# A change to a kernel

A Trainium2 kernel in raw Bass. Each change is traced through the code before it is run; then its result is given, and at the end why.

## The inputs

From the reference program:

~~~python
kernel_name = 'mk_xattn_seq_d2_seqx_r8_74cde1'
~~~

The reference program's inputs, by name, type and shape:

~~~text
x: float32 [16, 128, 256]
ctx_2048: float32 [16, 128, 256]
mask_1x1xSxS2_fc1: float32 [1, 1, 128, 128]
mask_Bx1xSxS2_ff1: float32 [16, 1, 128, 128]
L0_xattn_ln1_s: float32 [256]
L0_xattn_ln1_b: float32 [256]
L0_xattn_w_qkv: float32 [256, 768]
L0_xattn_b_qkv: float32 [768]
L0_xattn_w_ao: float32 [256, 256]
L0_xattn_b_ao: float32 [256]
L0_xattn_ln2_s: float32 [256]
L0_xattn_ln2_b: float32 [256]
L0_xattn_w_q: float32 [256, 256]
L0_xattn_b_q: float32 [256]
L0_xattn_w_kv: float32 [256, 512]
L0_xattn_b_kv: float32 [512]
L0_xattn_w_co: float32 [256, 256]
L0_xattn_b_co: float32 [256]
L0_xattn_ln3_s: float32 [256]
L0_xattn_ln3_b: float32 [256]
L0_xattn_w1: float32 [256, 1024]
L0_xattn_b1: float32 [1024]
L0_xattn_w2: float32 [1024, 256]
L0_xattn_b2: float32 [256]
L1_xattn_ln1_w: float32 [256]
L1_xattn_ln1_b: float32 [256]
L1_xattn_ln2_w: float32 [256]
L1_xattn_ln2_b: float32 [256]
L1_xattn_maa_x: float32 [256]
L1_xattn_maa_w1: float32 [256, 160]
L1_xattn_maa_w2: float32 [5, 32, 256]
L1_xattn_maa_stack: float32 [5, 256]
L1_xattn_time_decay: float32 [256]
L1_xattn_decay_w1: float32 [256, 64]
L1_xattn_decay_w2: float32 [64, 256]
L1_xattn_faaaa: float32 [32, 8]
L1_xattn_Wr: float32 [256, 256]
L1_xattn_Wk: float32 [256, 256]
L1_xattn_Wv: float32 [256, 256]
L1_xattn_Wg: float32 [256, 256]
L1_xattn_Wo: float32 [256, 256]
L1_xattn_gn_w: float32 [256]
L1_xattn_gn_b: float32 [256]
L1_xattn_ffn_maa_k: float32 [256]
L1_xattn_ffn_maa_r: float32 [256]
L1_xattn_ffn_Wk: float32 [256, 256]
L1_xattn_ffn_Wr: float32 [256, 256]
L1_xattn_ffn_Wv: float32 [256, 256]
~~~

## The kernel

This version passes the check below. Parts that the changes do not touch are left out, as marked.

~~~python
from contextlib import ExitStack
import numpy as np
import concourse.bass as bass
from concourse import mybir
F32 = mybir.dt.float32
I32 = mybir.dt.int32
ALU = mybir.AluOpType
ACT = mybir.ActivationFunctionType
AX_X = mybir.AxisListType.X
B, T, C = 16, 128, 256
P = 128
CT = C // P
NH, HD = 16, 16
RH, RS = 32, 8
F = 4 * C
FT = F // P
MIX, ME = 5, 32
# ... lines 18 to 24 stand in the diff
           ("o", CT * C), ("fk", CT * C), ("fr", CT * C), ("fv", CT * C)]
W_AT, W_END = {}, 0
for _name, _n in WEIGHTS:
    W_AT[_name] = W_END
    W_END += _n
W_CUT1, W_CUT2 = W_AT["w1"], W_AT["o"]
COLS = [("ln1_s", 2), ("ln1_b", 2), ("bq0", 2), ("bk0", 2), ("ln2_s", 2), ("ln2_b", 2), ("bq1", 2), ("bk1", 2),
        ("ln3_s", 2), ("ln3_b", 2), ("b1", 8), ("r1_w", 2), ("r1_b", 2), ("maa_x", 2), ("stack", 10), ("td", 2),
        ("u", 2), ("r2_w", 2), ("r2_b", 2), ("fmk", 2), ("fmr", 2)]
C_AT, C_END = {}, 0
for _name, _n in COLS:
    C_AT[_name] = C_END
    C_END += _n
ROWS = ["bv0", "ao", "bv1", "co", "b2", "gn_w", "gn_b"]
K_ID, K_SEL, K_PAR, K_POW, K_END = 0, P, P + 32, P + 34, P + 35
MIX_TURNS = [(1, 4), (0, 3), (2,)]
SP_ORDER = [
    ("b_vstore", 0, 4), ("b_vspread", 0, 4), ("b_wspread", 0, 4), ("d_store", 0, 6), ("a_load", 0, 0)]
PE_ORDER = [
    ("a_prob_turn", (1, 1), 2), ("b_turn", 1, 3), ("d_keyrec", 0, 5), ("d_keyrec", 1, 5), ("a_prob_turn", (1, 2), 2),
    ("a_prob_turn", (1, 3), 2), ("b_low1", 0, 3), ("a_pv", 1, 2), ("d_val", 0, 5), ("a_scores", 0, 1),
    ("b_low2", 0, 3), ("a_enc_turn", 0, 1), ("a_out", 1, 2), ("d_own", 0, 4), ("b_low2", 2, 3), ("d_read", 0, 4),
    ("a_prob_turn", (0, 0), 1), ("a_val", 1, 1), ("b_decay1", 0, 3), ("d_oturn", 0, 4), ("b_keyrec", 0, 3),
    ("b_keyrec", 1, 3), ("a_prob_turn", (0, 1), 1), ("a_key", 1, 1), ("b_valgate", 0, 3), ("a_prob_turn", (0, 2), 1),
    ("b_valgate", 1, 3), ("a_prob_turn", (0, 3), 1), ("d_yturn", 0, 4), ("b_decay2", 0, 3), ("a_pv", 0, 1),
    ("d_out", 0, 4), ("b_turn", 0, 2), ("a_out", 0, 1), ("b_mlp1", 0, 2), ("b_mlp1", 1, 2), ("a_turn", 1, 1),
# ... lines 51 to 70 stand in the diff
    ("a_exps", (0, 1, 0), 1), ("d_ocopy", 0, 4), ("a_exps", (0, 1, 1), 1), ("a_prob_copy", (0, 0), 1),
    ("a_exps", (0, 2, 0), 1), ("a_exps", (0, 2, 1), 1), ("d_squares", 0, 4), ("b_keyrec", 0, 3),
# ... lines 73 to 93 stand in the diff
    with ExitStack() as ctx:
        def sb(name, shape):
            return ctx.enter_context(nc.sbuf_tensor(name, [P, *shape], F32))
        def pb(name, shape):
            return ctx.enter_context(nc.psum_tensor(name, [P, *shape], F32))
        X = sb("X", [B, C])
        MASK = sb("MASK", [B + 1, T])
        MADD = sb("MADD", [3, T])
        S0 = sb("S0", [B, CT, RS])
        PREV = sb("PREV", [B, CT, 2])
        W = sb("W", [W_END])
# ... lines 105 to 107 left out
        CST = sb("CST", [K_END])
        KB = sb("KB", [2, 2, CT])
        GNC = sb("GNC", [2, CT])
        A_ST, A_MV, A_RS = sb("A_ST", [6]), sb("A_MV", [2]), sb("A_RS", [1])
        A_N = sb("A_N", [C])
# ... lines 113 to 118 left out
        SC = sb("SC", [GRP, GH, T])
        NMX, SUM, RINV = sb("NMX", [NH]), sb("SUM", [2, NH]), sb("RINV", [2, NH])
        RW, RB = sb("RW", [C]), sb("RB", [CT, T])
        PT = sb("PT", [GRP, GH, T])
        CTX = sb("CTX", [CT, T])
# ... lines 124 to 130 stand in the diff
        DT, DW, EW = sb("DT", [T]), sb("DW", [CT, T]), sb("EW", [CT, T])
        WD1, MW = sb("WD1", [CT, P]), sb("MW", [C])
# ... lines 133 to 146 left out
        D_ST, D_MV, D_RS = sb("D_ST", [6]), sb("D_MV", [2]), sb("D_RS", [1])
        D_N = sb("D_N", [C])
# ... lines 149 to 153 left out
        PS_B = pb("PS_B", [2, 512])
        PS_D = pb("PS_D", [512])
        def sem(name):
            return ctx.enter_context(nc.semaphore(name))
# ... lines 158 to 161 left out
        a_rstd = sem("a_rstd")
        a_nrm = sem("a_nrm")
        a_lnps = sem("a_lnps")
# ... lines 165 to 174 left out
        a_q = sem("a_q")
        a_score = sem("a_score")
        a_masked = sem("a_masked")
        a_less = sem("a_less")
        a_added = sem("a_added")
        a_max = sem("a_max")
        a_exp = sem("a_exp")
        a_inv = sem("a_inv")
        a_wide = sem("a_wide")
        a_rb = sem("a_rb")
# ... lines 185 to 193 left out
        b_rstd = sem("b_rstd")
        b_nrm = sem("b_nrm")
        b_lnps = sem("b_lnps")
# ... lines 197 to 206 stand in the diff
        b_first = sem("b_first")
        b_sx = sem("b_sx")
# ... lines 209 to 254 left out
        d_rstd = sem("d_rstd")
        d_nrm = sem("d_nrm")
        d_lnps = sem("d_lnps")
# ... lines 258 to 274 left out
        in_wb = sem("in_wb")
        in_mw = sem("in_mw")
# ... lines 277 to 283 stand in the diff
        set_bvt = sem("set_bvt")
        set_bo = sem("set_bo")
# ... lines 286 to 288 left out
        set_self = sem("set_self")
        stored = sem("stored")
        IN_FIRST, IN_WQ, IN_ROWS, IN_WA, IN_REST, IN_STATES, IN_WB, IN_WD = (16 * n for n in (3, 1, 2, 1, 2, 2, 1, 1))
# ... lines 292 to 298 stand in the diff
            at = W_AT[name] + kt * n
            return W[:, at + lo:at + hi]
        def col(name, k=0, n=1):
            return COL[:, C_AT[name] + k:C_AT[name] + k + n]
        def row(name):
            return ROW[:, ROWS.index(name), :]
        def over_tokens(ap, n, m=T):
            return ap.unsqueeze(2).to_broadcast([P, n, m])
        def over_heads(ap):
            return ap.unsqueeze(1).to_broadcast([P, GH, T])
# ... lines 309 to 311 left out
            return ap.rearrange("p (t n) -> p t n", t=CT)
        def run(pieces, order, i):
            for name, arg, lag in order:
                if 0 <= i - lag < B:
                    pieces[name](i - lag, arg)
        def later(b, a=0):
            return b > 0 or a > 0
        def named(*functions):
            return {f.__name__: f for f in functions}
        block = ctx.enter_context(nc.Block())
        @block.sync
        def _(sp):
            sp.dma_start(X[:, 0, :], x[0]).then_inc(in_first, 16)
            sp.dma_start(CST[:, :], consts).then_inc(in_first, 16)
            sp.dma_start(CRAW[0:C_END, :], cols).then_inc(in_first, 16)
            sp.dma_start(W[:, 0:W_AT["ao"]], weights[:, 0:W_AT["ao"]]).then_inc(in_wq, 16)
            sp.dma_start(ROW[:, :, :], rows.unsqueeze(0).to_broadcast([P, len(ROWS), C])).then_inc(in_rows, 16)
            sp.dma_start(MASK[:, B, :], mask_self).then_inc(in_rows, 16)
            sp.dma_start(W[:, W_AT["ao"]:W_CUT1], weights[:, W_AT["ao"]:W_CUT1]).then_inc(in_wa, 16)
            sp.dma_start(ENC[:, :], enc[0]).then_inc(in_enc, 16)
            sp.dma_start(MASK[:, 0:B, :], mask_cross.rearrange("b q k -> q b k")).then_inc(in_rest, 16)
            sp.dma_start(X[:, 1:B, :], x[1:B].rearrange("b s c -> s b c")).then_inc(in_rest, 16)
            sp.dma_start(W[:, W_CUT1:W_CUT2], weights[:, W_CUT1:W_CUT2]).then_inc(in_wb, 16)
            for k, i in enumerate((3, 4)):
                sp.dma_start(MW[k * ME:(k + 1) * ME, :],
                             weights[i * ME % P:i * ME % P + ME, W_AT["maa2"] + i * C:W_AT["maa2"] + (i + 1) * C])\
                  .then_inc(in_mw, 16)
            flat = enc[:, 2:2 + RS, :].rearrange("b s c -> b (s c)")
            with nc.allow_non_contiguous_dma(reason="32-byte pieces of the first states"):
# ... lines 341 to 344 left out
            sp.dma_start(W[:, W_CUT2:W_END], weights[:, W_CUT2:W_END]).then_inc(in_wd, 16)
            def d_store(b, _):
                sp.wait_ge(d_fin, b + 1)
                sp.dma_start(out[b], X[:, b, :]).then_inc(stored, 16)
# ... lines 349 to 367 left out
            pieces = named(a_load, b_vstore, b_vspread, b_wspread, d_store)
# ... lines 369 to 372 left out
        def _(pe):
# ... lines 374 to 390 left out
            def a_enc_turn(b, _):
                pe.wait_ge(in_enc, 16 * b + 16)
                pe.wait_ge(a_masked, 8 * b + 1)
                turn(turns, ENC).then_inc(a_encps, 1)
            def a_turn(b, a):
                pe.wait_ge(a_nrm, 2 * b + a + 1)
                if a:
                    pe.wait_ge(a_enc, b + 1)
                elif later(b):
                    pe.wait_ge(a_masked, 8 * b - 3)
                turn(turns, A_N).then_inc(a_lnps, 1)
            def a_val(b, a):
                pe.wait_ge(a_masked, max(8 * b + 4 * a - 2, 0))
# ... lines 404 to 413 left out
            def a_key(b, a):
                pe.wait_ge(a_masked, max(8 * b + 4 * a - 1, 0))
# ... lines 416 to 423 left out
            def a_query(b, a):
# ... lines 425 to 427 left out
                pe.wait_ge(a_masked, 8 * b + 4 * a)
# ... lines 429 to 438 left out
            def a_scores(b, a):
# ... lines 440 to 442 left out
                for t in range(CT):
                    for g in range(GRP):
                        at = slice(32 * g, 32 * g + 32)
# ... lines 446 to 449 left out
                if not later(b, a):
# ... lines 451 to 453 left out
                    to_tokens(PS_D[:, C:2 * C], "co", C, 0, BVT[:, 1]).then_inc(set_bo, 1)
# ... lines 455 to 464 left out
            def a_pv(b, a):
                pe.wait_ge(a_pt, 8 * b + 4 * a + 4)
                for t in range(CT):
                    for par in range(2):
                        for g in range(GRP):
                            last = pe.matmul(PS_T[32 * g:32 * g + 32, t * T:(t + 1) * T],
                                             VP[:, GRP * t + g, par, :], PT[:, g, 2 * t + par, :],
# ... lines 472 to 474 left out
            def a_out(b, a):
                pe.wait_ge(a_ctx, 2 * b + a + 1)
                if not later(b, a):
                    pe.wait_ge(in_wa, IN_WA)
                to_tokens(PS_T[:, C:2 * C], "co" if a else "ao", C, 0, CTX).then_inc(a_ops, 1)
            def b_turn(b, k):
                pe.wait_ge(b_nrm, 2 * b + k + 1)
# ... lines 482 to 485 left out
                turn(PS_B[:, 0, 0:C], B_N).then_inc(b_lnps, 1)
            def b_mlp1(b, k):
                if not later(b, k):
                    pe.wait_ge(in_wb, IN_WB)
                if k == 0:
# ... lines 491 to 498 stand in the diff
                                     start=(kt == 0), stop=(kt == FT - 1))
                if k:
                    last.then_inc(b_dnps, 1)
            def b_low1(b, _):
                pe.wait_ge(b_xx, b + 1)
                for m, lo in enumerate((0, 3 * ME)):
                    for kt in range(CT):
                        last = pe.matmul(PS_B[:, 1, m * T:(m + 1) * T], w("maa1", kt, C, lo, lo + P), XX[:, kt, :],
                                         start=(kt == 0), stop=(kt == CT - 1))
                last.then_inc(b_m1ps, 1)
            def b_low2(b, n):
                if n == 0:
                    pe.wait_ge(b_mt, b + 1)
                    if not later(b):
                        pe.wait_ge(in_mw, 32)
                    for t in range(CT):
                        for m in range(CT):
                            for bank, at in ((0, ME), (1, 0)):
                                by = MW[:, m * P:(m + 1) * P] if t else w("maa2", 1 - bank, C, m * P, (m + 1) * P)
                                last = pe.matmul(PS_B[:, bank, t * C + m * T:t * C + (m + 1) * T], by[at:at + ME],
                                                 MT[at:at + ME, t, :], start=True, stop=True)
                else:
                    pe.wait_ge(b_mix, 3 * b + 1)
                    for m in range(CT):
                        last = pe.matmul(PS_B[:, 0, m * T:(m + 1) * T], w("maa2", 2, C, m * P, (m + 1) * P), MT[:, 0, :],
                                         start=True, stop=True)
                last.then_inc(b_m2ps, 1)
            def b_decay1(b, _):
# ... lines 527 to 534 left out
            def b_keyrec(b, k):
                if k:
                    to_channels(PS_B[:, 0, C:2 * C], "r", C, 0, MX[:, 3]).then_inc(b_krps, 1)
# ... lines 538 to 541 left out
            def b_decay2(b, _):
# ... lines 543 to 547 left out
            def b_valgate(b, k):
                if k:
                    to_channels(PS_B[:, 0, C:2 * C], "g", C, 0, MX[:, 4]).then_inc(b_vgps, 1)
# ... lines 551 to 570 left out
            def d_read(b, _):
                pe.wait_ge(d_cv, b + 1)
                pe.wait_ge(d_rs, 2 * b + 2)
                for t in range(CT):
                    for half in range(2):
                        at = 32 * (2 * t + half)
# ... lines 577 to 593 left out
            def d_turn(b, _):
                pe.wait_ge(d_nrm, b + 1)
                turn(PS_D[:, 0:C], D_N).then_inc(d_lnps, 1)
# ... lines 597 to 608 left out
            pieces = named(a_enc_turn, a_turn, a_val, a_key, a_query, a_scores, a_prob_turn, a_pv,
# ... lines 610 to 612 left out
            for i in range(B + LAG):
                run(pieces, PE_ORDER, i)
        @block.vector
        def _(dve):
# ... lines 617 to 622 left out
            for a in range(2):
                for par in range(2):
                    last = dve.tensor_scalar(KB[:, a, par, :], col(f"bk{a}", 0, 2), CST[:, K_PAR + par:K_PAR + par + 1],
                                             None, ALU.mult)
            last.then_inc(set_dve, 1)
            def row_stats(b, stat, ST):
                dve.bn_stats(ST[:, :], X[:, b, :]).then_inc(stat, 1)
            def moments(n, stat, var, ST, MV):
                dve.wait_ge(stat, n + 1)
                dve.bn_aggr(MV[:, :], ST[:, :]).then_inc(var, 1)
            def a_stats(b, a):
# ... lines 634 to 637 left out
                dve.wait_ge(a_var, 2 * b + a)
                row_stats(b, a_stat, A_ST)
# ... lines 640 to 645 stand in the diff
                    .then_inc(a_q, 1)
            def a_mask(b, arg):
                a, g = arg
                dve.wait_ge(a_score, 8 * b + 4 * a + g + 1)
                if not later(b, a) and g == 0:
                    dve.wait_ge(in_rows, IN_ROWS)
                if later(b, a):
                    dve.wait_ge(a_turned, 8 * b + 4 * a + g - 3)
                if not later(b) and a and g == 0:
                    dve.wait_ge(in_rest, IN_REST)
                mask = MASK[:, b, :] if a else MASK[:, B, :]
                dve.tensor_tensor(SC[:, g], PS_S[:, g], over_heads(mask), ALU.mult).then_inc(a_masked, 1)
                if not later(b, a) and g == 0:
                    dve.wait_ge(set_bo, 1)
# ... lines 660 to 665 stand in the diff
                dve.tensor_reduce(NMX[:, GH * g:GH * g + GH], SC[:, g], AX_X, ALU.max, negate=True)\
                    .then_inc(a_max, 1)
            def a_inverse(b, a):
                dve.wait_ge(a_exp, 8 * b + 4 * a + 4)
                dve.wait_ge(a_wide, max(2 * b + a - 1, 0))
                dve.reciprocal(RINV[:, a], SUM[:, a]).then_inc(a_inv, 1)
            def a_context(b, a):
                dve.wait_ge(a_rb, 2 * b + a + 1)
                dve.wait_ge(a_ops, 2 * b + a)
                dve.tensor_tensor(CTX[:, :, :], tiles(PS_T[:, 0:C]), RB[:, :, :], ALU.mult).then_inc(a_ctx, 1)
            def a_sum(b, a):
                dve.wait_ge(a_ops, 2 * b + a + 1)
                dve.wait_ge(a_bias, 2 * b + a + 1)
                dve.tensor_tensor(X[:, b, :], PS_T[:, C:2 * C], X[:, b, :], ALU.add).then_inc(a_res, 1)
            def b_stats(b, k):
# ... lines 681 to 684 left out
                dve.wait_ge(b_var, 2 * b + k)
                row_stats(b, b_stat, B_ST)
# ... lines 687 to 707 stand in the diff
                dve.tensor_tensor(X[:, b, :], PS_B[:, 1, 0:C], X[:, b, :], ALU.add).then_inc(b_res, 1)
            def b_mixed(b, _):
                dve.wait_ge(b_sx, b + 1)
                for t in range(CT):
                    last = dve.scalar_tensor_tensor(XX[:, t, :], SX[:, t, :], col("maa_x", t), XN[:, t, 1:T + 1],
                                                    ALU.mult, ALU.add)
                last.then_inc(b_xx, 1)
            def b_streams(b, n):
                dve.wait_ge(b_m2ps, 2 * b + (2 if n == 2 else 1))
                for k, i in enumerate(MIX_TURNS[n]):
                    for t in range(CT):
                        at = k * C + t * T
                        last = dve.scalar_tensor_tensor(MX[:, i, t, :], PS_B[:, n % 2, at:at + T], col("stack", 2 * i + t),
                                                        SX[:, t, :], ALU.add, ALU.mult)
                last.then_inc(b_mix, 1)
            def b_gate(b, _):
                dve.wait_ge(b_tg, b + 1)
                dve.wait_ge(d_yt, b)
                dve.scalar_tensor_tensor(G[:, :], TG[:, :], 1.0, PS_B[:, 0, C:2 * C], ALU.add, ALU.mult)\
                    .then_inc(b_g, 1)
            def d_outer(b, t):
# ... lines 729 to 733 left out
                dve.tensor_tensor(AJ[:, t, :, 1:T], V8[:, t, :, 0:T - 1], k, ALU.mult).then_inc(d_a, 1)
# ... lines 735 to 742 left out
            def d_ruk(b, _):
# ... lines 744 to 748 left out
            def d_rstate(b, _):
                dve.wait_ge(d_s, 2 * b + 1)
                r = KR[:, 1, 0, :].unsqueeze(1).to_broadcast([P, RS, T])
                dve.tensor_tensor(SS[:, 0], SS[:, 0], r, ALU.mult).then_inc(d_rs, 1)
# ... lines 753 to 764 left out
            def d_output(b, _):
# ... lines 766 to 774 left out
            def d_means(b, _):
                dve.wait_ge(d_o, b + 1)
                dve.tensor_reduce(GM[:, :], heads(O[:, :]), AX_X, ALU.add).then_inc(d_m, 1)
            def d_centre(b, _):
                dve.wait_ge(d_m, b + 1)
                dve.scalar_tensor_tensor(heads(O[:, :]), over_tokens(GM[:, :], RH, RS), -1.0 / RS, heads(O[:, :]),
                                         ALU.mult, ALU.add).then_inc(d_cen, 1)
            def d_spread(b, _):
                dve.wait_ge(d_sq, b + 1)
                dve.tensor_reduce(GV[:, :], heads(OQ[:, :]), AX_X, ALU.add).then_inc(d_v, 1)
            def d_guess(b, step):
                if step == 0:
                    dve.wait_ge(d_v, b + 1)
                    dve.tensor_scalar(GE[:, :], GV[:, :], 1.0 / RS, EPS, ALU.mult, ALU.add).then_inc(d_gr, 1)
# ... lines 789 to 792 left out
                else:
                    dve.wait_ge(d_gr, 12 * b + 2)
                    dve.tensor_scalar(GY[:, :].bitcast(I32), GT[:, :].bitcast(I32), -1.0, float(0x5F3759DF),
                                      ALU.mult, ALU.add).then_inc(d_gr, 1)
            def d_newton(b, arg):
# ... lines 798 to 802 left out
                elif step == 1:
                    dve.tensor_tensor(GT[:, :], GT[:, :], GY[:, :], ALU.mult).then_inc(d_gr, 1)
                else:
                    dve.scalar_tensor_tensor(GY[:, :], GT[:, :], 1.5, GY[:, :], ALU.add, ALU.mult)\
                        .then_inc(d_gr, 1)
            def d_gated(b, _):
# ... lines 809 to 811 left out
                dve.scalar_tensor_tensor(YT[:, :, :], YA[:, :, :], 0.5, tiles(G[:, :]), ALU.mult, ALU.mult)\
                    .then_inc(d_yt, 1)
            def d_sum(b, _):
                dve.wait_ge(d_wops, b + 1)
                dve.tensor_tensor(X[:, b, :], PS_D[:, 0:C], X[:, b, :], ALU.add).then_inc(d_res, 1)
            def d_stats(b, _):
# ... lines 818 to 820 left out
            def d_moments(b, _):
                dve.wait_ge(d_nrm, b)
                moments(b, d_stat, d_var, D_ST, D_MV)
            def d_mixed(b, k):
                dve.wait_ge(d_sx, b + 1)
                dst, name = ((XK, "fmk"), (XR, "fmr"))[k]
                for t in range(CT):
                    last = dve.scalar_tensor_tensor(dst[:, t, :], SM[:, t, :], col(name, t), XM[:, t, 1:T + 1],
                                                    ALU.mult, ALU.add)
                last.then_inc(d_xkr, 1)
            def d_mixing(b, _):
# ... lines 832 to 839 stand in the diff
            for i in range(B + LAG):
                run(pieces, DVE_ORDER, i)
        @block.scalar
        def _(act):
            act.wait_ge(in_first, IN_FIRST)
            act.wait_ge(set_dve, 3)
            def turned(dst, src, s, bias):
                for t in range(CT):
                    last = act.activation(dst[:, t, :], src[:, t * T:(t + 1) * T], ACT.Identity,
                                          bias=col(bias, t), scale=col(s, t))
# ... lines 850 to 854 left out
            def a_scale(b, a):
                act.wait_ge(a_lnps, 2 * b + a + 1)
# ... lines 857 to 864 left out
            def a_key(b, arg):
                a, par = arg
                act.wait_ge(a_kps, 2 * b + a + 1)
                for t in range(CT):
                    last = act.activation(KP[:, par, t, :], keys[:, t * T:(t + 1) * T], ACT.Identity,
                                          bias=KB[:, a, par, t:t + 1], scale=CST[:, K_PAR + par:K_PAR + par + 1])
# ... lines 871 to 875 left out
            def a_exps(b, arg):
# ... lines 877 to 880 left out
                for j in range(half * GH // 2, (half + 1) * GH // 2):
                    h, k = GH * g + j, NH // 2 * (j // 2) + 2 * g + j % 2
                    last = act.activation(SC[:, g, j, :], SC[:, g, j, :], ACT.Exp, bias=NMX[:, h:h + 1],
# ... lines 884 to 886 left out
            def a_prob_copy(b, arg):
                a, g = arg
# ... lines 889 to 891 left out
            def a_widen(b, a):
                act.wait_ge(a_inv, 2 * b + a + 1)
                act.wait_ge(a_pvps, 2 * b + a)
                act.activation(RW[:, :].rearrange("p (h d) -> p h d", d=HD), over_tokens(RINV[:, a], NH, HD), ACT.Copy)\
# ... lines 896 to 900 left out
            def b_scale(b, k):
                act.wait_ge(b_lnps, 2 * b + k + 1)
                if k:
                    act.wait_ge(b_xx, b)
                    act.wait_ge(b_mx, 3 * b)
# ... lines 906 to 920 stand in the diff
            def b_decay1(b, _):
                act.wait_ge(b_d1ps, b + 1)
                act.activation(DT[:, :], PS_B[:, 1, 0:T], ACT.Tanh).then_inc(b_dt, 1)
            def b_keyrec(b, _):
# ... lines 925 to 927 left out
                act.activation(KR[:, :, :, :].rearrange("p a t n -> p (a t n)"), PS_B[:, 0, :], ACT.Copy)\
                    .then_inc(b_kr, 1)
            def b_decay2(b, _):
                act.wait_ge(b_d2ps, b + 1)
                for t in range(CT):
                    last = act.activation(DW[:, t, :], PS_B[:, 1, t * T:t * T + T], ACT.Exp, bias=col("td", t))
                last.then_inc(b_wd, 1)
            def b_decays(b, _):
                act.wait_ge(b_wd, b + 1)
                act.wait_ge(b_w8, 32 * b)
                act.activation(EW[:, :, 1:T], DW[:, :, 0:T - 1], ACT.Exp, scale=-1.0).then_inc(b_ew, 1)
            def b_values(b, _):
# ... lines 940 to 942 left out
                act.activation(VC[:, :, :], tiles(PS_B[:, 0, 0:C]), ACT.Copy).then_inc(b_v, 1)
            def b_gatetanh(b, _):
                act.wait_ge(b_vgps, b + 1)
                act.wait_ge(b_g, b)
                act.activation(TG[:, :], PS_B[:, 0, C:2 * C], ACT.Tanh, scale=0.5).then_inc(b_tg, 1)
# ... lines 948 to 954 left out
            def d_squares(b, _):
                act.wait_ge(d_cen, b + 1)
                act.activation(OQ[:, :], O[:, :], ACT.Square).then_inc(d_sq, 1)
            def d_relu2(b, _):
                act.wait_ge(d_relu, b + 1)
                act.activation(KK[:, :, :], RL[:, :, :], ACT.Square).then_inc(d_kk, 1)
            def d_affine(b, _):
                act.wait_ge(d_yps, b + 1)
                act.wait_ge(d_yt, b)
                for t in range(CT):
                    last = act.activation(YA[:, t, :], PS_D[:, t * T:(t + 1) * T], ACT.Identity,
                                          bias=GNC[:, 1, t:t + 1], scale=GNC[:, 0, t:t + 1])
                last.then_inc(d_ya, 1)
            def d_scale(b, _):
                act.wait_ge(d_lnps, b + 1)
                act.wait_ge(d_xkr, 2 * b)
                turned(XM[:, :, 1:T + 1], PS_D[:, 0:C], "r2_w", "r2_b").then_inc(d_ln, 1)
            def d_keyrec(b, _):
                act.wait_ge(d_krps, b + 1)
                act.wait_ge(d_fin, b)
# ... lines 975 to 981 stand in the diff
        @block.gpsimd
        def _(pool):
            pool.wait_ge(in_first, IN_FIRST)
            def inverse_root(n, eps, MV, RS_):
# ... lines 986 to 1005 stand in the diff
            def a_addbias(b, a):
                pool.wait_ge(a_nrm, 2 * b + a + 1)
                if not later(b, a):
                    pool.wait_ge(set_rows, 1)
                pool.tensor_tensor(X[:, b, :], X[:, b, :], row("co" if a else "ao"), ALU.add).then_inc(a_bias, 1)
            def a_before(b, _):
                pool.wait_ge(a_enc, b + 1)
                pool.tensor_copy(PREV[:, b, :, :], A_ET[:, :, 0:2]).then_inc(a_prev, 1)
            def a_lessmask(b, _):
                if not later(b):
                    pool.wait_ge(in_rest, IN_REST)
                pool.wait_ge(a_added, max(8 * b - 8, 0))
                pool.tensor_scalar(MADD[:, b % 2, :], MASK[:, b, :], 1.0, 10000.0, ALU.subtract, ALU.mult)\
                    .then_inc(a_less, 1)
            def a_addmask(b, arg):
                a, g = arg
                if not later(b, a) and g == 0:
                    pool.wait_ge(in_rows, IN_ROWS)
                    pool.tensor_scalar(MADD[:, 2, :], MASK[:, B, :], -1.0, 1.0, ALU.mult, ALU.add)\
                        .then_inc(set_self, 1)
                    pool.wait_ge(set_self, 1)
                    pool.tensor_scalar(MADD[:, 2, :], MADD[:, 2, :], -10000.0, 0.0, ALU.mult, ALU.add)\
                        .then_inc(set_self, 1)
                    pool.wait_ge(set_self, 2)
                if a and g == 0:
                    pool.wait_ge(a_less, b + 1)
                pool.wait_ge(a_masked, 8 * b + 4 * a + g + 1)
                if a:
                    pool.tensor_tensor(SC[:, g], SC[:, g], over_heads(MADD[:, b % 2, :]), ALU.add).then_inc(a_added, 1)
                else:
                    pool.tensor_tensor(SC[:, g], SC[:, g], over_heads(MADD[:, 2, :]), ALU.add).then_inc(a_added, 1)
            def b_root(b, k):
                pool.wait_ge(b_var, 2 * b + k + 1)
# ... lines 1039 to 1046 stand in the diff
            def b_addbias(b, _):
                pool.wait_ge(b_nrm, 2 * b + 1)
                pool.tensor_tensor(X[:, b, :], X[:, b, :], row("b2"), ALU.add).then_inc(b_bias, 1)
# ... lines 1050 to 1052 left out
            def b_shift(b, _):
# ... lines 1054 to 1056 left out
                pool.tensor_tensor(SX[:, :, :], XN[:, :, 0:T], XN[:, :, 1:T + 1], ALU.subtract).then_inc(b_sx, 1)
            def d_shift(b, _):
# ... lines 1059 to 1061 left out
                pool.tensor_tensor(SM[:, :, :], XM[:, :, 0:T], XM[:, :, 1:T + 1], ALU.subtract).then_inc(d_sx, 1)
            def b_addnorm(b, n):
                pool.wait_ge(b_mix, 3 * b + n + 1)
                for i in MIX_TURNS[n]:
                    last = pool.tensor_tensor(MX[:, i], MX[:, i], XN[:, :, 1:T + 1], ALU.add)
                last.then_inc(b_mx, 1)
            def d_first_states(b, _):
                if not later(b):
# ... lines 1070 to 1072 left out
            def d_rstate(b, _):
                pool.wait_ge(d_s, 2 * b + 2)
                r = KR[:, 1, 1, :].unsqueeze(1).to_broadcast([P, RS, T])
                pool.tensor_tensor(SS[:, 1], SS[:, 1], r, ALU.mult).then_inc(d_rs, 1)
            def d_norm(b, _):
                pool.wait_ge(d_gr, 12 * b + 12)
                pool.tensor_tensor(heads(O[:, :]), heads(O[:, :]), over_tokens(GY[:, :], RH, RS), ALU.mult)\
                    .then_inc(d_n, 1)
            def d_root(b, _):
                pool.wait_ge(d_var, b + 1)
                inverse_root(b, d_eps, D_MV, D_RS).then_inc(d_rstd, 1)
            def d_before(b, _):
                if not later(b):
                    pool.wait_ge(in_wd, IN_WD)
                    fv = W[:, W_AT["fv"]:W_AT["fv"] + CT * C]
                    pool.tensor_scalar(fv, fv, 0.5, 0.0, ALU.mult, ALU.add).then_inc(set_fv, 1)
                pool.wait_ge(d_sx, b)
                pool.tensor_copy(XM[:, :, 0:1], PREV[:, b, :, 0:1]).then_inc(d_first, 1)
# ... lines 1091 to 1097 stand in the diff
def kernel(**inputs):
    import concourse.bacc as _bacc
# ... lines 1100 to 1108 left out
    def padded(m, shape, at=0):
        out = np.zeros(shape, m.dtype)
        out[at:at + m.shape[0], :m.shape[1]] = m
        return out
    parts = {
        "qkv": packed(l0("w_qkv")), "ao": packed(l0("w_ao")), "q": packed(l0("w_q")), "kv": packed(l0("w_kv")),
        "co": packed(l0("w_co")), "w1": packed(l0("w1")), "w2": packed(l0("w2")),
# ... lines 1116 to 1151 left out
~~~

## The check

Each version is built for the chip and then run in the instruction-level simulator with its race detector on. The run must end, and the outputs must be finite and agree with the reference within bounds. A version can fail by a data race, a semaphore race, a deadlock, NaN or inf, wrong values, a read of memory that it has not written, or a refusal by the build. The simulator fills memory that was never written with NaN and refuses most reads of bytes that still belong to an earlier tile.

## Change 1, to the kernel above

~~~diff
--- before.py
+++ after.py
@@ -18,7 +18,6 @@
 DE = 64
 GRP, GH = 4, 4
 EPS = 1e-5
-GELU_C, GELU_A = 0.7978845608028654, 0.044715
 WEIGHTS = [("qkv", CT * 3 * C), ("ao", CT * C), ("q", CT * C), ("kv", CT * 2 * C), ("co", CT * C),
            ("w1", CT * F), ("w2", FT * C), ("maa1", CT * C), ("maa2", MIX * C), ("dec1", CT * DE), ("dec2", C),
            ("r", CT * C), ("k", CT * C), ("v", CT * C), ("g", CT * C),
@@ -51,20 +50,19 @@
     ("d_turn", 0, 4), ("a_query", 1, 1), ("a_scores", 1, 1), ("b_mlp2", 0, 2), ("a_turn", 0, 0), ("b_mlp2", 1, 2),
     ("a_val", 0, 0), ("a_prob_turn", (1, 0), 1), ("a_key", 0, 0), ("a_query", 0, 0)]
 DVE_ORDER = [
-    ("b_moments", 1, 3), ("a_maxima", (1, 3), 2), ("d_outer", 1, 4), ("a_query", 0, 1), ("d_mixed", 0, 5),
+    ("b_moments", 1, 3), ("b_normal", 1, 3), ("a_addmask", (1, 3), 2), ("a_maxima", (1, 3), 2), ("d_outer", 1, 4), ("a_query", 0, 1), ("d_mixed", 0, 5),
     ("d_mixed", 1, 5), ("d_scan", 0, 4), ("a_inverse", 1, 2), ("b_mixed", 0, 3), ("d_scan", 1, 4),
     ("d_rstate", 0, 4), ("a_context", 1, 2), ("d_mixing", 0, 5), ("a_mask", (0, 0), 1), ("a_mask", (0, 1), 1),
     ("a_mask", (0, 2), 1), ("b_streams", 0, 3), ("a_maxima", (0, 0), 1), ("a_sum", 1, 2), ("d_own", 0, 4),
-    ("a_maxima", (0, 1), 1), ("b_streams", 1, 3), ("a_mask", (0, 3), 1), ("b_streams", 2, 3),
-    ("a_maxima", (0, 2), 1), ("d_output", 0, 4), ("d_means", 0, 4), ("d_centre", 0, 4), ("a_maxima", (0, 3), 1),
+    ("a_addmask", (0, 1), 1), ("a_maxima", (0, 1), 1), ("b_streams", 1, 3), ("a_mask", (0, 3), 1), ("b_streams", 2, 3),
+    ("a_maxima", (0, 2), 1), ("d_output", 0, 4), ("d_means", 0, 4), ("d_centre", 0, 4), ("a_addmask", (0, 3), 1), ("a_maxima", (0, 3), 1),
     ("d_spread", 0, 4), ("d_guess", 0, 4), ("d_guess", 1, 4), ("d_guess", 2, 4), ("d_newton", (0, 0), 4),
     ("d_newton", (0, 1), 4), ("d_newton", (0, 2), 4), ("d_newton", (1, 0), 4), ("d_newton", (1, 1), 4),
     ("d_newton", (1, 2), 4), ("d_newton", (2, 0), 4), ("d_newton", (2, 1), 4), ("d_newton", (2, 2), 4),
-    ("a_inverse", 0, 1), ("b_stats", 0, 2), ("b_moments", 0, 2), ("d_gated", 0, 4), ("b_gate", 0, 3),
-    ("d_ruk", 0, 3), ("a_context", 0, 1), ("d_sum", 0, 4), ("d_stats", 0, 4), ("d_moments", 0, 4), ("a_sum", 0, 1),
-    ("a_stats", 1, 1), ("a_moments", 1, 1), ("b_hidden", 0, 2), ("a_stats", 0, 0), ("a_moments", 0, 0),
-    ("b_cubes", 0, 2), ("b_hidden", 1, 2), ("d_outer", 0, 3), ("a_query", 1, 1), ("b_cubes", 1, 2), ("b_gelu", 0, 2),
-    ("a_mask", (1, 0), 1), ("b_gelu", 1, 2), ("a_mask", (1, 1), 1), ("a_mask", (1, 2), 1), ("a_maxima", (1, 0), 1),
+    ("a_inverse", 0, 1), ("b_stats", 0, 2), ("b_moments", 0, 2), ("b_normal", 0, 2), ("d_gated", 0, 4), ("b_gate", 0, 3),
+    ("d_ruk", 0, 3), ("a_context", 0, 1), ("d_sum", 0, 4), ("d_stats", 0, 4), ("d_moments", 0, 4), ("d_normal", 0, 4), ("a_sum", 0, 1),
+    ("a_stats", 1, 1), ("a_moments", 1, 1), ("a_normal", 1, 1), ("a_stats", 0, 0), ("a_moments", 0, 0), ("a_normal", 0, 0),
+    ("d_outer", 0, 3), ("a_query", 1, 1), ("a_mask", (1, 0), 1), ("a_mask", (1, 1), 1), ("a_mask", (1, 2), 1), ("a_maxima", (1, 0), 1),
     ("a_mask", (1, 3), 1), ("a_maxima", (1, 1), 1), ("b_sum", 0, 2), ("b_stats", 1, 2), ("a_maxima", (1, 2), 1)]
 ACT_ORDER = [
     ("a_enc_copy", 0, 1), ("d_own", 0, 4), ("a_exps", (0, 0, 0), 1), ("a_exps", (0, 0, 1), 1),
@@ -73,21 +71,20 @@
     ("a_exps", (0, 3, 0), 1), ("a_prob_copy", (0, 1), 1), ("a_exps", (0, 3, 1), 1), ("a_prob_copy", (0, 2), 1),
     ("b_decay1", 0, 3), ("a_widen", 0, 1), ("b_values", 0, 3), ("a_prob_copy", (0, 3), 1), ("d_affine", 0, 4),
     ("b_gatetanh", 0, 3), ("b_decay2", 0, 3), ("a_spread", 0, 1), ("a_val", 1, 1), ("b_scale", 0, 2),
-    ("b_decays", 0, 3), ("b_square", 0, 2), ("a_key", (1, 0), 1), ("a_scale", 1, 1), ("a_key", (1, 1), 1),
-    ("b_square", 1, 2), ("b_tanhs", 0, 2), ("d_scale", 0, 4), ("b_tanhs", 1, 2), ("a_scale", 0, 0),
+    ("b_decays", 0, 3), ("b_gelu", 0, 2), ("a_key", (1, 0), 1), ("a_scale", 1, 1), ("a_key", (1, 1), 1),
+    ("b_gelu", 1, 2), ("d_scale", 0, 4), ("a_scale", 0, 0),
     ("a_exps", (1, 0, 0), 1), ("a_exps", (1, 0, 1), 1), ("a_exps", (1, 1, 0), 1), ("a_exps", (1, 1, 1), 1),
     ("a_exps", (1, 2, 0), 1), ("a_prob_copy", (1, 0), 1), ("a_exps", (1, 2, 1), 1), ("a_exps", (1, 3, 0), 1),
     ("a_prob_copy", (1, 1), 1), ("b_scale", 1, 2), ("a_exps", (1, 3, 1), 1), ("d_keyrec", 0, 4),
     ("a_prob_copy", (1, 2), 1), ("d_relu2", 0, 4), ("a_widen", 1, 1), ("a_prob_copy", (1, 3), 1),
     ("a_key", (0, 0), 0), ("b_low", 0, 2), ("a_key", (0, 1), 0), ("a_val", 0, 0), ("a_spread", 1, 1)]
 POOL_ORDER = [
-    ("d_norm", 0, 4), ("b_root", 0, 2), ("d_final", 0, 5), ("b_normal", 0, 2), ("d_first_states", 0, 3),
-    ("d_before", 0, 4), ("b_addbias", 0, 2), ("d_root", 0, 4), ("d_normal", 0, 4), ("a_root", 1, 1),
-    ("a_normal", 1, 1), ("a_addbias", 1, 1), ("a_root", 0, 0), ("a_normal", 0, 0), ("d_shift", 0, 4),
-    ("a_addmask", (1, 0), 1), ("a_addmask", (1, 1), 1), ("a_addmask", (1, 2), 1), ("a_addmask", (1, 3), 1),
-    ("b_root", 1, 2), ("b_normal", 1, 2), ("b_shift", 0, 2), ("d_rstate", 0, 3), ("a_addmask", (0, 0), 0),
-    ("a_addmask", (0, 1), 0), ("b_addnorm", 0, 2), ("a_addmask", (0, 2), 0), ("b_addnorm", 1, 2),
-    ("a_lessmask", 0, 0), ("a_addmask", (0, 3), 0), ("a_before", 0, 0), ("a_addbias", 0, 0), ("b_addnorm", 2, 2)]
+    ("d_norm", 0, 4), ("b_root", 0, 2), ("d_final", 0, 5), ("d_first_states", 0, 3),
+    ("d_before", 0, 4), ("b_addbias", 0, 2), ("d_root", 0, 4), ("a_root", 1, 1),
+    ("a_addbias", 1, 1), ("a_root", 0, 0), ("d_shift", 0, 4),
+    ("a_addmask", (1, 0), 1), ("a_addmask", (1, 1), 1), ("a_addmask", (1, 2), 1), ("b_root", 1, 2), ("b_shift", 0, 2), ("d_rstate", 0, 3), ("a_addmask", (0, 0), 0),
+    ("b_addnorm", 0, 2), ("a_addmask", (0, 2), 0), ("b_addnorm", 1, 2),
+    ("a_lessmask", 0, 0), ("a_before", 0, 0), ("a_addbias", 0, 0), ("b_addnorm", 2, 2)]
 LAG = max(lag for order in (SP_ORDER, PE_ORDER, DVE_ORDER, ACT_ORDER, POOL_ORDER) for _, _, lag in order)
 def build(nc, x, enc, mask_self, mask_cross, weights, cols, rows, consts, out):
     spill = nc.dram_tensor("values_by_head", [2, CT, P, T], F32, kind="Internal").ap()
@@ -124,7 +121,7 @@
         B_ST, B_MV, B_RS = sb("B_ST", [6]), sb("B_MV", [2]), sb("B_RS", [1])
         B_N = sb("B_N", [C])
         B_LT = sb("B_LT", [CT, T])
-        HX, HQ, HG = sb("HX", [FT, T]), sb("HQ", [FT, T]), sb("HG", [FT, T])
+        HG = sb("HG", [FT, T])
         XN, SX, XX = sb("XN", [CT, T + 1]), sb("SX", [CT, T]), sb("XX", [CT, T])
         MT = sb("MT", [CT, T])
         MX = sb("MX", [MIX, CT, T])
@@ -197,10 +194,6 @@
         b_ln = sem("b_ln")
         b_bias = sem("b_bias")
         b_up = sem("b_up")
-        b_hx = sem("b_hx")
-        b_sq = sem("b_sq")
-        b_cube = sem("b_cube")
-        b_tanh = sem("b_tanh")
         b_hg = sem("b_hg")
         b_dnps = sem("b_dnps")
         b_res = sem("b_res")
@@ -277,7 +270,6 @@
         in_wd = sem("in_wd")
         set_col = sem("set_col")
         set_dve = sem("set_dve")
-        set_w2 = sem("set_w2")
         set_wd1 = sem("set_wd1")
         set_fv = sem("set_fv")
         set_bv = sem("set_bv")
@@ -292,7 +284,7 @@
         ident = CST[:, K_ID:K_ID + P]
         hsel = CST[:, K_SEL:K_SEL + P // RS]
         hsel32 = CST[:, K_SEL:K_SEL + 32]
-        BVT = HX[:, 0:2 * CT, :].rearrange("p (k t) n -> p k t n", t=CT)
+        BVT = HG[:, 0:2 * CT, :].rearrange("p (k t) n -> p k t n", t=CT)
         spread = PS_T[:, C:2 * C]
         turns, values, keys, queries = (PS_S[:, k].rearrange("p j n -> p (j n)")[:, 0:C] for k in range(4))
         def w(name, kt, n, lo, hi):
@@ -491,8 +483,6 @@
                     pe.wait_ge(b_ln, 2 * b + 1)
                 to_channels(PS_B[:, 1 - k, :], "w1", F, k * (F // 2), B_LT, FT // 2).then_inc(b_up, 1)
             def b_mlp2(b, k):
-                if not later(b, k):
-                    pe.wait_ge(set_w2, 1)
                 pe.wait_ge(b_hg, 2 * b + k + 1)
                 for kt in range(k * FT // 2, (k + 1) * FT // 2):
                     last = pe.matmul(PS_B[:, 1, 0:C], HG[:, kt, :], w("w2", kt, C, 0, C),
@@ -640,6 +630,20 @@
             def a_moments(b, a):
                 dve.wait_ge(a_nrm, 2 * b + a)
                 moments(2 * b + a, a_stat, a_var, A_ST, A_MV)
+            def normalise(b, MV, RS_, N):
+                return dve.tensor_scalar(N[:, :], X[:, b, :], MV[:, 0:1], RS_[:, 0:1], ALU.subtract, ALU.mult)
+            def a_normal(b, a):
+                dve.wait_ge(a_rstd, 2 * b + a + 1)
+                dve.wait_ge(a_lnps, 2 * b + a)
+                normalise(b, A_MV, A_RS, A_N).then_inc(a_nrm, 1)
+            def b_normal(b, k):
+                dve.wait_ge(b_rstd, 2 * b + k + 1)
+                dve.wait_ge(b_lnps, 2 * b + k)
+                normalise(b, B_MV, B_RS, B_N).then_inc(b_nrm, 1)
+            def d_normal(b, _):
+                dve.wait_ge(d_rstd, b + 1)
+                dve.wait_ge(d_lnps, b)
+                normalise(b, D_MV, D_RS, D_N).then_inc(d_nrm, 1)
             def a_query(b, a):
                 dve.wait_ge(a_qps, 2 * b + a + 1)
                 dve.tensor_tensor(QT[:, :, :], tiles(queries), over_tokens(col(f"bq{a}", 0, 2), CT), ALU.add)\
@@ -660,6 +664,15 @@
                     for k, name in enumerate(("ao", "co")):
                         last = dve.tensor_tensor(row(name), PS_D[:, k * C:(k + 1) * C], row(name), ALU.add)
                     last.then_inc(set_rows, 1)
+            def a_addmask(b, arg):
+                a, g = arg
+                dve.wait_ge(a_masked, 8 * b + 4 * a + g + 1)
+                if not later(b, a):
+                    dve.wait_ge(set_self, 2)
+                if a:
+                    dve.wait_ge(a_less, b + 1)
+                dve.tensor_tensor(SC[:, g], SC[:, g], over_heads(MADD[:, b % 2 if a else 2, :]), ALU.add)\
+                    .then_inc(a_added, 1)
             def a_maxima(b, arg):
                 a, g = arg
                 dve.wait_ge(a_added, 8 * b + 4 * a + g + 1)
@@ -687,21 +700,6 @@
             def b_moments(b, k):
                 dve.wait_ge(b_nrm, 2 * b + k)
                 moments(2 * b + k, b_stat, b_var, B_ST, B_MV)
-            def b_hidden(b, k):
-                dve.wait_ge(b_up, 2 * b + k + 1)
-                h = HX[:, k * FT // 2:(k + 1) * FT // 2, :]
-                dve.tensor_tensor(h, PS_B[:, 1 - k, :].rearrange("p (m n) -> p m n", n=T),
-                                  over_tokens(col("b1", k * FT // 2, FT // 2), FT // 2), ALU.add).then_inc(b_hx, 1)
-            def b_cubes(b, k):
-                h = slice(k * FT // 2, (k + 1) * FT // 2)
-                dve.wait_ge(b_sq, 2 * b + k + 1)
-                dve.scalar_tensor_tensor(HQ[:, h, :], HQ[:, h, :], GELU_C, HX[:, h, :], ALU.add, ALU.mult)\
-                    .then_inc(b_cube, 1)
-            def b_gelu(b, k):
-                h = slice(k * FT // 2, (k + 1) * FT // 2)
-                dve.wait_ge(b_tanh, 2 * b + k + 1)
-                dve.scalar_tensor_tensor(HG[:, h, :], HQ[:, h, :], 1.0, HX[:, h, :], ALU.add, ALU.mult)\
-                    .then_inc(b_hg, 1)
             def b_sum(b, _):
                 dve.wait_ge(b_dnps, b + 1)
                 dve.wait_ge(b_bias, b + 1)
@@ -832,8 +830,8 @@
                 dve.wait_ge(d_rr, b + 1)
                 dve.wait_ge(d_fps, b + 1)
                 dve.scalar_tensor_tensor(RR[:, :], RR[:, :], 1.0, PS_D[:, 0:C], ALU.add, ALU.mult).then_inc(d_f, 1)
-            pieces = named(a_stats, a_moments, a_query, a_mask, a_maxima, a_inverse, a_context, a_sum,
-                           b_stats, b_moments, b_hidden, b_cubes, b_gelu, b_sum,
+            pieces = named(a_stats, a_moments, a_normal, b_normal, d_normal, a_query, a_mask, a_addmask, a_maxima, a_inverse, a_context, a_sum,
+                           b_stats, b_moments, b_sum,
                            b_mixed, b_streams, b_gate, d_outer, d_scan, d_ruk, d_rstate, d_own, d_output, d_means,
                            d_centre, d_spread, d_guess, d_newton, d_gated, d_sum, d_stats,
                            d_moments, d_mixed, d_mixing)
@@ -906,15 +904,14 @@
                     turned(XN[:, :, 1:T + 1], PS_B[:, 0], "r1_w", "r1_b").then_inc(b_ln, 1)
                 else:
                     turned(B_LT, PS_B[:, 0], "ln3_s", "ln3_b").then_inc(b_ln, 1)
-            def b_square(b, k):
-                h = slice(k * FT // 2, (k + 1) * FT // 2)
-                act.wait_ge(b_hx, 2 * b + k + 1)
-                act.activation(HQ[:, h, :], HX[:, h, :], ACT.Square, scale=(GELU_A * GELU_C) ** 0.5)\
-                    .then_inc(b_sq, 1)
-            def b_tanhs(b, k):
-                h = slice(k * FT // 2, (k + 1) * FT // 2)
-                act.wait_ge(b_cube, 2 * b + k + 1)
-                act.activation(HQ[:, h, :], HQ[:, h, :], ACT.Tanh).then_inc(b_tanh, 1)
+            def b_gelu(b, k):
+                act.wait_ge(b_up, 2 * b + k + 1)
+                act.wait_ge(b_dnps, b)
+                for m in range(FT // 2):
+                    at = k * FT // 2 + m
+                    last = act.activation(HG[:, at, :], PS_B[:, 1 - k, m * T:(m + 1) * T], ACT.Gelu_apprx_tanh,
+                                          bias=col("b1", at))
+                last.then_inc(b_hg, 1)
             def b_low(b, _):
                 act.wait_ge(b_m1ps, b + 1)
                 act.activation(MT[:, :, :], tiles(PS_B[:, 1, 0:C]), ACT.Tanh).then_inc(b_mt, 1)
@@ -975,7 +972,7 @@
                 act.activation(RL[:, :, :], tiles(PS_D[:, 0:C]), ACT.Relu).then_inc(d_relu, 1)
                 act.activation(RR[:, :], PS_D[:, C:2 * C], ACT.Tanh, scale=0.5).then_inc(d_rr, 1)
             pieces = named(a_enc_copy, a_scale, a_val, a_key, a_exps, a_prob_copy, a_widen, a_spread,
-                           b_scale, b_square, b_tanhs, b_low, b_decay1, b_keyrec, b_decay2, b_decays, b_values,
+                           b_scale, b_gelu, b_low, b_decay1, b_keyrec, b_decay2, b_decays, b_values,
                            b_gatetanh, d_own, d_ocopy, d_squares, d_affine, d_scale, d_keyrec, d_relu2)
             for i in range(B + LAG):
                 run(pieces, ACT_ORDER, i)
@@ -986,20 +983,6 @@
                 pool.tensor_scalar(RS_[:, 0:1], MV[:, 1:2], 1.0, EPS, ALU.mult, ALU.add).then_inc(eps, 1)
                 pool.wait_ge(eps, n + 1)
                 return pool.tensor_tensor(RS_[:, 0:1], RS_[:, 0:1], CST[:, K_POW:K_POW + 1], ALU.pow)
-            def normalise(b, MV, RS_, N):
-                return pool.tensor_scalar(N[:, :], X[:, b, :], MV[:, 0:1], RS_[:, 0:1], ALU.subtract, ALU.mult)
-            def a_normal(b, a):
-                pool.wait_ge(a_rstd, 2 * b + a + 1)
-                pool.wait_ge(a_lnps, 2 * b + a)
-                normalise(b, A_MV, A_RS, A_N).then_inc(a_nrm, 1)
-            def b_normal(b, k):
-                pool.wait_ge(b_rstd, 2 * b + k + 1)
-                pool.wait_ge(b_lnps, 2 * b + k)
-                normalise(b, B_MV, B_RS, B_N).then_inc(b_nrm, 1)
-            def d_normal(b, _):
-                pool.wait_ge(d_rstd, b + 1)
-                pool.wait_ge(d_lnps, b)
-                normalise(b, D_MV, D_RS, D_N).then_inc(d_nrm, 1)
             def a_root(b, a):
                 pool.wait_ge(a_var, 2 * b + a + 1)
                 inverse_root(2 * b + a, a_eps, A_MV, A_RS).then_inc(a_rstd, 1)
@@ -1039,8 +1022,6 @@
                 inverse_root(2 * b + k, b_eps, B_MV, B_RS).then_inc(b_rstd, 1)
                 if not later(b, k):
                     pool.wait_ge(in_wb, IN_WB)
-                    w2 = W[:, W_AT["w2"]:W_AT["w2"] + FT * C]
-                    pool.tensor_scalar(w2, w2, 0.5, 0.0, ALU.mult, ALU.add).then_inc(set_w2, 1)
                     pool.memset(WD1[:, :, DE:P], 0.0)
                     dec1 = W[:, W_AT["dec1"]:W_AT["dec1"] + CT * DE].rearrange("p (k e) -> p k e", e=DE)
                     pool.tensor_copy(WD1[:, :, 0:DE], dec1).then_inc(set_wd1, 1)
@@ -1091,7 +1072,7 @@
             def d_final(b, _):
                 pool.wait_ge(d_f, b + 1)
                 pool.tensor_tensor(X[:, b, :], RR[:, :], X[:, b, :], ALU.add).then_inc(d_fin, 1)
-            pieces = named(a_root, a_normal, b_normal, d_normal, b_shift, d_shift, d_final, a_addbias, a_before, a_lessmask, a_addmask, b_root, b_addbias, b_addnorm,
+            pieces = named(a_root, b_shift, d_shift, d_final, a_addbias, a_before, a_lessmask, a_addmask, b_root, b_addbias, b_addnorm,
                            d_first_states, d_rstate, d_norm, d_root, d_before)
             for i in range(B + LAG):
                 run(pieces, POOL_ORDER, i)
~~~

### Trace

1. The hunks, in order.
 - The constants `GELU_C` and `GELU_A` go.
 - `DVE_ORDER` gains the three normals and `a_addmask` for (1,3), (0,1) and (0,3). It loses `b_hidden`, `b_cubes` and `b_gelu`.
 - `ACT_ORDER` swaps the squares and tanhs for `b_gelu`.
 - `POOL_ORDER` loses the normals and those three `a_addmask` entries.
 - The SBUF tensors HX and HQ go.
 - The semaphores `b_hx`, `b_sq`, `b_cube`, `b_tanh` and `set_w2` go.
 - BVT moves from HX to HG.
 - `b_mlp2` drops its `set_w2` wait.
 - DVE gains `normalise`, `a_normal`, `b_normal`, `d_normal` and `a_addmask`; ACT gains a Gelu; Pool loses the normals and the halving of w2.
 - The `named` lists follow.

2. GELU arithmetic. The old result was `(tanh + 1) * h`, with w2 halved in SBUF. `ACT.Gelu_apprx_tanh` with `bias=col("b1", at)` returns the complete function, and the halving of w2 is removed with its only wait. Both sides of the factor 0.5 change together. The bias is a [P,1] SBUF operand and the input is fp32 PSUM. ScalarE may read PSUM and write SBUF. This closes.

3. Does HG have ordered readers and writers? For k=0, `at` runs over 0..3, from bank 1; for k=1 it runs over 4..7, from bank 0. The wait is `b_up >= 2b+k+1`, with one increment per `b_mlp1` on PE. The overwrite for batch b waits `b_dnps >= b`, so `b_mlp2` of batch b-1 has finished reading. `b_mlp2` waits `b_hg >= 2b+k+1` before it writes `PS_B[:, 1]`; for k=0 that follows the read of bank 1. Both halves close.

4. Does BVT in HG get overwritten too early? The printed reader is `to_tokens(PS_D[:, C:2*C], "co", C, 0, BVT[:, 1])` inside `a_scores` of batch 0, on PE. `b_gelu` of batch 0 waits `b_up >= 1`, which comes from a PE matmul one iteration later. The Trainium skill states that matmuls start and complete in program order, so the BVT reads precede that increment. The writer of BVT is in lines left out.

5. The normals on DVE: can DVE and Pool block each other? `b_normal` (0, lag 2) follows `b_moments` and waits `b_rstd >= 2b+1`. Pool's `b_root` (0, lag 2) waits `b_var`, which `b_moments` raises. It stands behind only `d_norm`, which needs the `d_newton` steps already earlier in DVE order. `d_normal` waits on `d_root`; before that Pool passes `d_final`, `d_first_states`, `d_before` and `b_addbias`, whose `b_nrm` comes from the earlier `b_normal`. `a_normal` (1, lag 1) follows `a_root`. `a_addbias` (1) then has its `a_nrm`, and `a_root` (0,0) can run. `b_normal` (1, lag 3) opens the next DVE iteration, while Pool's `b_root` (1, lag 2) is in the previous one. The printed lines show no cycle.

6. The normals' data. A_N is written after `a_lnps >= 2b+a`, so PE has read the former contents. MV and RS are covered by `a_rstd`, whose producer waited on `a_var`. The next `a_moments` waits `a_nrm >= 2b+a`. The write of X by `a_addbias` still waits `a_nrm`. These close.

7. `set_self`: Pool raises it to 1, then 2, inside its (0,0) entry of batch 0. DVE's `a_addmask` at b=0, a=0 waits `set_self >= 2`, so MADD slot 2 is complete. For a=1, DVE waits `a_less >= b+1`. This closes.

8. `a_added` now has two raisers. For batch b, a=0, Pool raises for g=0 and g=2, and DVE for g=1 and g=3. For a=1, Pool raises for g=0, 1, 2 and DVE for g=3. The consumer still waits by count: `dve.wait_ge(a_added, 8 * b + 4 * a + g + 1)`. Is each count tied to a fixed set of increments?

 - b=0, (0,0): the wait is for 1. The only increment that can already be out without DVE progress is Pool's, and Pool's first is g=0. It closes.
 - b=0, (0,1): DVE issues `a_addmask` (0,1), then `a_maxima` (0,1) with a wait for 2. Pool's next entries after (0,0) are `b_addnorm` 0 and `a_addmask` (0,2). At pool iteration 0, `b_addnorm` has i - 2 < 0 and is skipped.
 - Pool's (0,2) waits only `a_masked >= 3`. DVE reaches that with `a_mask` (0,2), which stands before `a_maxima` (0,0) and before `a_addmask` (0,1).

 So a value of 2 can be {Pool g=0, DVE g=1} or {Pool g=0, Pool g=2}.

9. Does another edge hold Pool's g=2 behind DVE's g=1? `a_addmask` on Pool prints just the `a_masked` wait for a=0, g=2. In a middle trip, b=5, `b_addnorm` 0 of batch 3 stands between and waits `b_mix >= 10`, raised by `b_streams` 0. That piece is in the same DVE iteration, between `a_mask` (0,2) and `a_maxima` (0,0), again before `a_addmask` (0,1). The wait is then for 42, and Pool's increments for g=0 and g=2 can meet it from 40. The last batch, b=15, has the same order with a wait for 122. Nothing orders the two increments in any trip.

10. The consequence in memory: `a_maxima` (0,1) reads `SC[:, 1]`, written by the DVE instruction directly before it. The Trainium skill says that a VectorE read directly after a VectorE write, with no semaphore between them, can be stale, since the automatic DRAIN after each op is no visibility fence. If Pool's g=2 supplies the second count, the reduce may read unfinished scores. The unordered data access is a result of the ambiguous count.

11. The other counts. (0,2) waits 8b+3: before DVE issues g=3, only three increments exist, so all three are required. (0,3) waits 8b+4, the complete half. (1,0) to (1,2) count Pool's in-order increments, since DVE's (1,3) is issued after those maxima. (1,3) waits 8b+8, the complete batch. `a_lessmask` waits for a whole batch, 8b-8. Only (0,1) is ambiguous, in each batch.

12. Weighing. GELU, HG and the normals close as far as printed. The count at `a_maxima` (0,1) is ambiguous from batch 0 on every schedule, because no edge orders the two increments that can meet it. A race detector should name it as a semaphore race; the data race on `SC[:, 1]` that follows from it is second. The forecast is a failure by semaphore race.

Verdict before the run: it fails with a semaphore race (chance of passing: 4 in 100).

### Result

The version failed with a semaphore race.

~~~text
SemaphoreRace: DVE (I-4824) waits for semaphore $121 a_added >= 2, which can be met by DVE (I-4822) (incremented it to 2) and also by Pool (I-10777) (incremented it to 3): on hardware the wait may pass after either.
~~~

## Trying a fix

Step 8 found this fault: `a_added` reaches 2 by DVE's (0,1) add or Pool's (0,2) add, the message's I-4822 and I-10777. I-4824 is the waiting `a_maxima`. Pool's (0,2) add must follow DVE's; one Pool wait supplies that and leaves every count intact.

~~~diff
--- before.py
+++ after.py
@@ -1014,4 +1014,6 @@
                     pool.wait_ge(a_less, b + 1)
                 pool.wait_ge(a_masked, 8 * b + 4 * a + g + 1)
+                if not a and g == 2:
+                    pool.wait_ge(a_added, 8 * b + 2)
                 if a:
                     pool.tensor_tensor(SC[:, g], SC[:, g], over_heads(MADD[:, b % 2, :]), ALU.add).then_inc(a_added, 1)
~~~

The increments of the first half become Pool 0, DVE 1, Pool 2, DVE 3, each ordered after the last, so 8b+2 has one meaning. The new risk is a deadlock: Pool now waits for DVE's (0,1) add. The Pool work that the printed DVE pieces before it need, such as `a_addbias` (1), stands earlier in Pool's order. Left-out waits and a second hidden fault remain the smaller risk. Chance of passing: 86 in 100.

The patched version passed the check.

The pass confirms that one Pool wait removes the race and brings no deadlock; the patched version was not run on a chip. It cures the fault, since 8b+2 can now be reached only with DVE's (0,1) add. It also adds more order than the data need: Pool's (0,2) add touches `SC[:, 2]`, yet waits for the add on `SC[:, 1]`, so their overlap is given up.

## Why change 1 failed

The deciding rule is in the message: a wait may not be met by either of two unordered increments. An increment that a wait does not count is safe when it is ordered after the wait, or after the increments that the wait counted. Pool's (0,2) add was ordered after neither.

Before the change Pool alone raised `a_added`, in queue order, so position and count agreed.

On a chip. The wait may pass before DVE's add has landed, and the Trainium skill measures stale VectorE reads after an adjacent VectorE write without a semaphore. The effect on the outputs was not run.

The trace in hindsight. Step 8 decided it: it named the wait and both pairs of increments that could meet it. Recounted, step 9 holds: b=5 gives a wait for 42 and `b_mix >= 10`, and b=15 gives 122. The failing run settles only batch 0's (0,1), and that the later batches are ambiguous too rests on the code. The patched version orders (0,1) in every batch and leaves the other counts as they were; its pass agrees with step 11. Step 10's data race on `SC[:, 1]` is likely and is not named by the message; in the patched version the wait for 8b+2 covers DVE's own add. Step 4 left BVT's writer to omitted lines, and the waits of `d_first_states`, which step 5 passes over, are omitted too; the patched version retains both parts and passes.

To carry over. When work that raises one counting semaphore is split between two engines, check for each count that a wait names whether a later increment of one engine can stand in for the awaited increment of the other.
